# Batched spatial self-attention with residual, in split fp32r matmuls

A Trainium2 kernel in raw Bass, and a series of changes to it. Each change is traced through the code, then its result is given.

For each of four images the tensor engine projects q, k and v, and each product is built from fp32r high and low parts. A first pass of `scores` into `slot` gives row maxima (vector) and exponential sums (scalar), whose combined shift is stored as two extra rows of `q_b`. A second pass, `scores_t`, then yields normalised weights after one `Exp`; `weigh_v` accumulates them with v in the `acc` banks, and `finish` adds `bv` and x into `o_sb`. The work runs in eight units, two halves per image; each compute engine except gpsimd, and SP, loops over the first three images and runs the last one unrolled, while gpsimd loads and splits the later images. Counting semaphores are the ordering between engines, and several are primed so that the first waits pass.

## The reference

~~~python
import numpy as np
import jax
import jax.numpy as jnp
def _softmax(x, axis=-1):
    return jax.nn.softmax(x, axis=axis)
def _gelu(x):
    return jax.nn.gelu(x, approximate=True)
def _silu(x):
    return jax.nn.silu(x)
def _sigmoid(x):
    return jax.nn.sigmoid(x)
def _layernorm(x, axis=-1, eps=1e-05):
    m = jnp.mean(x, axis=axis, keepdims=True)
    v = jnp.var(x, axis=axis, keepdims=True)
    return (x - m) / jnp.sqrt(v + eps)
def _scatter_add(tgt, idx, src, axis=0):
    return tgt.at[idx].add(src)
def _segment_sum(src, seg, n):
    return jax.ops.segment_sum(src, seg, n)
kernel_name = 'mk_conv_seq_d1_conv_nchw512_r2_c1aab3'
def setup_inputs(seed: int=0):
    np.random.seed(seed)
    _w = jnp.asarray
    def _rec_inputs():
        import jax
        import jax.numpy as jnp
        _gk = jax.random.key(seed)
        x = 7.22e-05 + 1 * jax.random.normal(jax.random.fold_in(_gk, 1), (4, 256, 32, 32), jnp.float32)
        return x
    x = _rec_inputs()
    def _L0_conv_setup():
        import jax, jax.numpy as jnp
        import numpy as np
        C = 256
        CQK = C // 8
        key = jax.random.key(seed)
        ks = jax.random.split(key, 7)
        s = 0.02
        x = jax.random.normal(ks[0], (4, C, 32, 32), dtype=jnp.float32)
        Wq = jax.random.normal(ks[1], (CQK, C), dtype=jnp.float32) * s
        bq = jnp.zeros((CQK,), dtype=jnp.float32)
        Wk = jax.random.normal(ks[2], (CQK, C), dtype=jnp.float32) * s
        bk = jnp.zeros((CQK,), dtype=jnp.float32)
        Wv = jax.random.normal(ks[3], (C, C), dtype=jnp.float32) * s
        bv = jnp.zeros((C,), dtype=jnp.float32)
        return {'x': x, 'Wq': Wq, 'bq': bq, 'Wk': Wk, 'bk': bk, 'Wv': Wv, 'bv': bv}
    _L0_conv_all = _L0_conv_setup()
    _L0_conv_in = {k: v for k, v in _L0_conv_all.items() if k in ('Wq', 'bq', 'Wk', 'bk', 'Wv', 'bv')}
    del _L0_conv_all
    return {'x': x, 'L0_conv_Wq': _L0_conv_in['Wq'], 'L0_conv_bq': _L0_conv_in['bq'], 'L0_conv_Wk': _L0_conv_in['Wk'], 'L0_conv_bk': _L0_conv_in['bk'], 'L0_conv_Wv': _L0_conv_in['Wv'], 'L0_conv_bv': _L0_conv_in['bv']}
def reference(x, L0_conv_Wq, L0_conv_bq, L0_conv_Wk, L0_conv_bk, L0_conv_Wv, L0_conv_bv):
    import jax
    import jax.numpy as jnp
    def _L0_conv_ref(x, Wq, bq, Wk, bk, Wv, bv):
        import jax, jax.numpy as jnp
        import numpy as np
        C = 256
        CQK = C // 8
        B, Cc, W, H = x.shape
        N = W * H
        xf = x.reshape(B, Cc, N)
        q = jnp.einsum('oc,bcn->bon', Wq, xf) + bq[None, :, None]
        k = jnp.einsum('oc,bcn->bon', Wk, xf) + bk[None, :, None]
        v = jnp.einsum('oc,bcn->bon', Wv, xf) + bv[None, :, None]
        scores = jnp.einsum('bqi,bqj->bij', q, k)
        attn = jax.nn.softmax(scores, axis=-1)
        out = jnp.einsum('bcj,bij->bci', v, attn)
        return out.reshape(B, Cc, W, H) + x
    def _gn(v, G=32, eps=1e-05):
        B_, C_, H_, W_ = v.shape
        g = v.reshape(B_, G, C_ // G, H_, W_)
        m = jnp.mean(g, axis=(2, 3, 4), keepdims=True)
        s = jnp.var(g, axis=(2, 3, 4), keepdims=True)
        return ((g - m) / jnp.sqrt(s + eps)).reshape(v.shape)
    def _ln_c(v, eps=1e-06):
        m = jnp.mean(v, axis=1, keepdims=True)
        s = jnp.var(v, axis=1, keepdims=True)
        return (v - m) / jnp.sqrt(s + eps)
    def _ln_t(v, eps=1e-05):
        m = jnp.mean(v, axis=-1, keepdims=True)
        s = jnp.var(v, axis=-1, keepdims=True)
        return (v - m) / jnp.sqrt(s + eps)
    def _to_tokens(v):
        B_, C_, H_, W_ = v.shape
        return v.reshape(B_, C_, H_ * W_).transpose(0, 2, 1)
    def _from_tokens(t, like):
        B_, C_, H_, W_ = like.shape
        return t.transpose(0, 2, 1).reshape(B_, C_, H_, W_)
    x = _L0_conv_ref(x, L0_conv_Wq, L0_conv_bq, L0_conv_Wk, L0_conv_bk, L0_conv_Wv, L0_conv_bv)
    return x
_drawn_inputs = setup_inputs
def setup_inputs(seed=0):
    import zlib
    import numpy as np
    out = dict(_drawn_inputs(seed))
    spreads = {'L0_conv_bq': (0.0, 0.8), 'L0_conv_bk': (0.0, 0.8), 'L0_conv_bv': (0.0, 0.1)}
    factors = {'L0_conv_Wq': 4.268, 'L0_conv_Wk': 4.042, 'L0_conv_Wv': 3.241}
    for name, (base, spread) in spreads.items():
        noise = np.random.default_rng([zlib.crc32(name.encode()), seed]).standard_normal(out[name].shape)
        drawn = base * np.exp(spread * noise) if base else spread * noise
        out[name] = jnp.asarray(drawn.astype(out[name].dtype))
    for name, factor in factors.items():
        out[name] = (out[name] * factor).astype(out[name].dtype)
    return out
~~~

## The kernel

This version passes the check below.

~~~python
from contextlib import ExitStack
import concourse.bass as bass
from concourse import mybir
def nonlocal_attention(nc, x, wqk_t, bias_qk, wv_t, bv, out):
    fp32 = mybir.dt.float32
    fp32r = mybir.dt.float32r
    ALU = mybir.AluOpType
    ACT = mybir.ActivationFunctionType
    AX = mybir.AxisListType
    P = 128
    BATCH, C, N = x.shape
    CQK = C // 8
    CT = C // P
    HALF = N // 2
    JT = N // P
    TH = JT // 2
    PER = 2 * JT
    RING = 4
    SHIFT = 3 * CQK
    K_A = SHIFT
    K_B = SHIFT + 2
    DMA = 16
    HI, LO = 0, 1
    x_v = x.rearrange("b (t p) n -> b p t n", p=P)
    out_v = out.rearrange("b (t p) n -> b p t n", p=P)
    ctx = ExitStack()
    with ctx:
        def sb(name, shape, dt=fp32):
            return ctx.enter_context(nc.sbuf_tensor(name, shape, dt))
        def sem(name):
            return ctx.enter_context(nc.semaphore(name))
        x_sb = sb("x_sb", [P, BATCH, CT, N])
        x_hi = sb("x_hi", [P, CT, N], fp32r)
        x_lo = sb("x_lo", [P, CT, N], fp32r)
        wqk = sb("wqk", [P, CT, P])
        wqk_hi = sb("wqk_hi", [P, CT, P], fp32r)
        wqk_lo = sb("wqk_lo", [P, CT, P], fp32r)
        wv = sb("wv", [P, CT, C])
        wv_hi = sb("wv_hi", [P, CT, C], fp32r)
        wv_lo = sb("wv_lo", [P, CT, C], fp32r)
        bias = sb("bias", [P, 1])
        lo_rows = sb("lo_rows", [P, 1])
        lo_bias = sb("lo_bias", [P, 1])
        bv_sb = sb("bv_sb", [P, CT])
        eye = sb("eye", [P, P])
        eye_r = sb("eye_r", [P, P], fp32r)
        ones = sb("ones", [P, N])
        qk_cut = sb("qk_cut", [P, N], fp32r)
        qk_parts = sb("qk_parts", [P, N], fp32r)
        q_a = sb("q_a", [P, N], fp32r)
        k_a = sb("k_a", [P, N], fp32r)
        q_b = sb("q_b", [P, N], fp32r)
        k_b = sb("k_b", [P, N], fp32r)
        v_hi = sb("v_hi", [P, JT, C], fp32r)
        v_lo = sb("v_lo", [P, JT, C], fp32r)
        dump = sb("dump", [P, 2, N])
        negmax = sb("negmax", [P, JT])
        rowsum = sb("rowsum", [P, JT])
        logsum = sb("logsum", [P, JT])
        shift = sb("shift", [P, JT])
        shift_parts = sb("shift_parts", [P, JT, 2], fp32r)
        w_full = sb("w_full", [P, RING, HALF])
        w_hi = sb("w_hi", [P, RING, HALF], fp32r)
        w_lo = sb("w_lo", [P, RING, HALF], fp32r)
        o_sb = sb("o_sb", [P, 2, CT, HALF])
        acc = [ctx.enter_context(nc.psum_tensor(f"acc{c}", [P, HALF], fp32)) for c in range(CT)]
        st = [ctx.enter_context(nc.psum_tensor(f"st{i}", [P, HALF], fp32)) for i in range(2)]
        slot = [ctx.enter_context(nc.psum_tensor(f"slot{i}", [P, N], fp32)) for i in range(2)]
        x0_in = [sem("x0_in0"), sem("x0_in1")]
        x_in = sem("x_in")
        wqk_in = sem("wqk_in")
        wv_in = sem("wv_in")
        small_in = sem("small_in")
        consts = sem("consts")
        eye_made = sem("eye_made")
        wcut = sem("wcut")
        wsplit = sem("wsplit")
        x_cut = sem("x_cut")
        x_split = sem("x_split")
        qk_ready = sem("qk_ready")
        qk_cut_done = sem("qk_cut_done")
        qk_split = sem("qk_split")
        a_in = [sem("a_in0"), sem("a_in1")]
        qb_in = [sem("qb_in0"), sem("qb_in1")]
        kb_in = [sem("kb_in0"), sem("kb_in1")]
        scores_ready = sem("scores_ready")
        negmax_ready = sem("negmax_ready")
        rowsum_ready = sem("rowsum_ready")
        logsum_ready = sem("logsum_ready")
        shift_full = sem("shift_full")
        shift_cut = sem("shift_cut")
        shift_ready = sem("shift_ready")
        row_ready = sem("row_ready")
        row_put = sem("row_put")
        v_ready = sem("v_ready")
        v_cut = sem("v_cut")
        v_split = sem("v_split")
        st_ready = sem("st_ready")
        exp_done = sem("exp_done")
        w_cut = sem("w_cut")
        w_split = sem("w_split")
        av_done = sem("av_done")
        acc_read = sem("acc_read")
        out_sent = [sem("out_sent0"), sem("out_sent1")]
        sp_passed = sem("sp_passed")
        pool_passed = sem("pool_passed")
        PRE = RING
        def cols(h):
            return slice(h * HALF, (h + 1) * HALF)
        block = ctx.enter_context(nc.Block())
        @block.sync
        def _(sp):
            for h in range(2):
                sp.sem_inc(out_sent[h], 1)
            sp.dma_start(wqk[:, :, :], wqk_t.rearrange("(t p) m -> p t m", p=P)).then_inc(wqk_in, DMA)
            for h in range(2):
                sp.dma_start(x_sb[:, 0, :, cols(h)], x_v[0, :, :, cols(h)]).then_inc(x0_in[h], DMA)
            sp.dma_start(wv[:, :, :], wv_t.rearrange("(t p) m -> p t m", p=P)).then_inc(wv_in, DMA)
            def stack(dst, row, src_row, h, done):
                sp.dma_start(dst[row * CQK:(row + 1) * CQK, cols(h)].bitcast(fp32),
                             qk_parts[src_row * CQK:(src_row + 1) * CQK, cols(h)].bitcast(fp32)).then_inc(done, DMA)
            def q_stack(dst, h, done):
                for row, src in enumerate((0, 2, 0)):
                    stack(dst, row, src, h, done)
            def k_stack(dst, h, done):
                for row, src in enumerate((1, 1, 3)):
                    stack(dst, row, src, h, done)
            def wait(done, count):
                sp.wait_ge(done, count)
                sp.sem_inc(sp_passed, 1)
            def stacks_a(b, first):
                for h in range(2):
                    wait(qk_split, 2 * b + h + 1)
                    if h == 0 and not first:
                        wait(scores_ready, JT * b)
                    q_stack(q_a, h, a_in[h])
                    k_stack(k_a, h, a_in[h])
            stacks_a(0, True)
            for h in range(2):
                q_stack(q_b, h, qb_in[h])
                k_stack(k_b, h, kb_in[h])
            def send(b, h):
                wait(acc_read, 2 * (2 * b + h) + 3)
                sp.dma_start(out_v[b, :, :, cols(h)], o_sb[:, h, :, :]).then_inc(out_sent[h], DMA)
            with sp.Fori(0, BATCH - 1) as b:
                stacks_a(b + 1, False)
                wait(st_ready, PER * b + JT)
                q_stack(q_b, 0, qb_in[0])
                send(b, 0)
                wait(st_ready, PER * b + JT + TH)
                k_stack(k_b, 0, kb_in[0])
                wait(st_ready, PER * b + PER)
                k_stack(k_b, 1, kb_in[1])
                q_stack(q_b, 1, qb_in[1])
                send(b, 1)
            send(BATCH - 1, 0)
            send(BATCH - 1, 1)
            for h in range(2):
                sp.wait_ge(out_sent[h], DMA * BATCH + 1)
        @block.gpsimd
        def _(pool):
            pool.dma_start(bias[:, :], bias_qk).then_inc(small_in, DMA)
            pool.dma_start(bv_sb[:, :], bv).then_inc(small_in, DMA)
            nc.gpsimd.memset(eye[:, :], 0.0).then_inc(eye_made, 1)
            pool.wait_ge(eye_made, 1)
            nc.gpsimd.affine_select(out=eye[:, :], in_=eye[:, :], compare_op=ALU.not_equal, fill=1.0,
                                    base=0, pattern=[[-1, P]], channel_multiplier=1).then_inc(eye_made, 1)
            for b in range(1, BATCH):
                pool.dma_start(x_sb[:, b, :, :], x_v[b]).then_inc(x_in, DMA)
                pool.wait_ge(x_in, DMA * b)
            with pool.Fori(0, BATCH - 1) as b:
                for h in range(2):
                    if h == 0:
                        pool.wait_ge(v_ready, 2 * b + 2)
                        pool.sem_inc(pool_passed, 1)
                    nc.gpsimd.tensor_copy(x_hi[:, :, cols(h)], x_sb[:, b + 1, :, cols(h)]).then_inc(x_cut, 1)
                for h in range(2):
                    pool.wait_ge(x_cut, 2 * b + h + 3)
                    pool.sem_inc(pool_passed, 1)
                    nc.gpsimd.tensor_tensor(x_lo[:, :, cols(h)], x_sb[:, b + 1, :, cols(h)],
                                            x_hi[:, :, cols(h)].bitcast(fp32), ALU.subtract).then_inc(x_split, 1)
        @block.scalar
        def _(act):
            act.preload_act_table_set("natural_log_exp_and_others")
            act.wait_ge(wqk_in, DMA)
            nc.scalar.activation(wqk_hi[:, :, :], wqk[:, :, :], ACT.Copy).then_inc(wcut, 1)
            for h in range(2):
                act.wait_ge(x0_in[h], DMA)
                nc.scalar.activation(x_hi[:, :, cols(h)], x_sb[:, 0, :, cols(h)], ACT.Copy).then_inc(x_cut, 1)
            act.wait_ge(wv_in, DMA)
            nc.scalar.activation(wv_hi[:, :, :], wv[:, :, :], ACT.Copy).then_inc(wcut, 1)
            act.wait_ge(eye_made, 2)
            nc.scalar.activation(eye_r[:, :], eye[:, :], ACT.Copy).then_inc(wcut, 1)
            act.wait_ge(consts, 3)
            nc.scalar.activation(k_b[SHIFT:K_B, :], ones[SHIFT:K_B, :], ACT.Copy).then_inc(wcut, 1)
            def cut_qk(b, h, first):
                act.wait_ge(qk_ready, 2 * b + h + 1)
                if first:
                    act.wait_ge(wsplit, 3)
                nc.scalar.activation(qk_cut[:, cols(h)], slot[h][:, 0:HALF], ACT.Identity,
                                     bias=lo_bias[:, :], scale=lo_rows[:, :]).then_inc(qk_cut_done, 1)
            def sum_exp(T, t):
                act.wait_ge(negmax_ready, T + 1)
                nc.scalar.activation(dump[:, t % 2, :], slot[(t + 1) % 2 if t < TH else t % 2][:, :], ACT.Exp,
                                     bias=negmax[:, t:t + 1], accum_out=rowsum[:, t:t + 1]).then_inc(rowsum_ready, 1)
            def log_sums(b, h):
                act.wait_ge(rowsum_ready, JT * b + TH * h + TH)
                nc.scalar.activation(logsum[:, TH * h:TH * h + TH], rowsum[:, TH * h:TH * h + TH],
                                     ACT.Ln).then_inc(logsum_ready, 1)
            def put_rows(b, h):
                act.wait_ge(row_ready, 2 * b + h + 1)
                nc.scalar.activation(q_b[SHIFT:K_B, cols(h)], slot[0][0:2, 0:HALF], ACT.Copy).then_inc(row_put, 1)
            def cut_v(b, g, first):
                act.wait_ge(v_ready, 2 * b + g + 1)
                if not first:
                    act.wait_ge(av_done, PRE + PER * (b - 1) + JT + TH * g + TH)
                nc.scalar.activation(v_hi[:, TH * g:TH * g + TH, :],
                                     slot[1][:, :].rearrange("p (j c) -> p j c", c=C), ACT.Copy).then_inc(v_cut, 1)
            def exp(n, j):
                act.wait_ge(st_ready, n + 1)
                act.wait_ge(w_split, n + 1)
                nc.scalar.activation(w_full[:, j % RING, :], st[j % 2][:, :], ACT.Exp).then_inc(exp_done, 1)
            for h in range(2):
                cut_qk(0, h, True)
            for t in range(TH):
                sum_exp(t, t)
            log_sums(0, 0)
            cut_v(0, 0, True)
            put_rows(0, 0)
            cut_v(0, 1, True)
            def unit(b, h, more):
                n = PER * b + JT * h
                nh = 1 - h
                nb = b + h
                scores = more or h == 0
                for j in range(JT):
                    exp(n + j, j)
                    if j < TH and scores:
                        sum_exp(JT * nb + TH * nh + j, TH * nh + j)
                    if j == TH - 1 and scores:
                        log_sums(nb, nh)
                    if h == 0 and more and j in (TH, TH + 1):
                        cut_qk(b + 1, j - TH, False)
                    if h == 1 and more and j == TH + 1:
                        cut_v(b + 1, 0, False)
                    if j == JT - 2 and scores:
                        put_rows(nb, nh)
                    if h == 1 and more and j == JT - 1:
                        cut_v(b + 1, 1, False)
            with act.Fori(0, BATCH - 1) as b:
                unit(b, 0, True)
                unit(b, 1, True)
            unit(BATCH - 1, 0, False)
            unit(BATCH - 1, 1, False)
        @block.vector
        def _(dve):
            dve.sem_inc(w_split, PRE)
            nc.vector.memset(lo_rows[0:2 * CQK, :], 0.0).then_inc(consts, 1)
            nc.vector.memset(lo_rows[2 * CQK:4 * CQK, :], 1.0).then_inc(consts, 1)
            nc.vector.memset(ones[SHIFT:SHIFT + 32, :], 1.0).then_inc(consts, 1)
            dve.wait_ge(wcut, 1)
            nc.vector.tensor_tensor(wqk_lo[:, :, :], wqk[:, :, :], wqk_hi[:, :, :].bitcast(fp32),
                                    ALU.subtract).then_inc(wsplit, 1)
            for h in range(2):
                dve.wait_ge(x_cut, h + 1)
                nc.vector.tensor_tensor(x_lo[:, :, cols(h)], x_sb[:, 0, :, cols(h)],
                                        x_hi[:, :, cols(h)].bitcast(fp32), ALU.subtract).then_inc(x_split, 1)
            dve.wait_ge(wcut, 2)
            nc.vector.tensor_tensor(wv_lo[:, :, :], wv[:, :, :], wv_hi[:, :, :].bitcast(fp32),
                                    ALU.subtract).then_inc(wsplit, 1)
            dve.wait_ge(small_in, 2 * DMA)
            dve.wait_ge(consts, 2)
            nc.vector.tensor_tensor(lo_bias[:, :], bias[:, :], lo_rows[:, :], ALU.mult).then_inc(wsplit, 1)
            def split_qk(b, h, first):
                dve.wait_ge(qk_cut_done, 2 * b + h + 1)
                if not first:
                    dve.wait_ge(qb_in[h], 3 * DMA * b)
                    dve.wait_ge(kb_in[h], 3 * DMA * b)
                nc.vector.scalar_tensor_tensor(out=qk_parts[:, cols(h)], in0=slot[h][:, 0:HALF], scalar=bias[:, :],
                                               in1=qk_cut[:, cols(h)].bitcast(fp32), op0=ALU.add, op1=ALU.subtract).then_inc(qk_split, 1)
            def row_max(T, t):
                dve.wait_ge(scores_ready, T + 1)
                nc.vector.tensor_reduce(out=negmax[:, t:t + 1], in_=slot[(t + 1) % 2 if t < TH else t % 2][:, :],
                                        op=ALU.max, axis=AX.X, negate=True).then_inc(negmax_ready, 1)
            def shifts(b, h, step):
                part = slice(TH * h, TH * h + TH)
                if step == 0:
                    dve.wait_ge(logsum_ready, 2 * b + h + 1)
                    nc.vector.tensor_tensor(shift[:, part], negmax[:, part], logsum[:, part],
                                            ALU.subtract).then_inc(shift_full, 1)
                elif step == 1:
                    dve.wait_ge(shift_full, 2 * b + h + 1)
                    nc.vector.tensor_copy(shift_parts[:, part, HI], shift[:, part]).then_inc(shift_cut, 1)
                else:
                    dve.wait_ge(shift_cut, 2 * b + h + 1)
                    nc.vector.tensor_tensor(shift_parts[:, part, LO], shift[:, part],
                                            shift_parts[:, part, HI].bitcast(fp32), ALU.subtract).then_inc(shift_ready, 1)
            def split_v(b, g):
                dve.wait_ge(v_cut, 2 * b + g + 1)
                part = slice(TH * g, TH * g + TH)
                nc.vector.tensor_tensor(v_lo[:, part, :], slot[1][:, :].rearrange("p (j c) -> p j c", c=C),
                                        v_hi[:, part, :].bitcast(fp32), ALU.subtract).then_inc(v_split, 1)
            def cut_w(n, j):
                dve.wait_ge(exp_done, n + 1)
                dve.wait_ge(av_done, n + 1)
                nc.vector.tensor_copy(w_hi[:, j % RING, :], w_full[:, j % RING, :]).then_inc(w_cut, 1)
            def split_w(n, j):
                dve.wait_ge(w_cut, n + 1)
                nc.vector.tensor_tensor(w_lo[:, j % RING, :], w_full[:, j % RING, :],
                                        w_hi[:, j % RING, :].bitcast(fp32), ALU.subtract).then_inc(w_split, 1)
            def finish(b, h, c):
                dve.wait_ge(av_done, PRE + PER * b + JT * h + JT)
                if c == 0:
                    dve.wait_ge(out_sent[h], DMA * b + 1)
                nc.vector.scalar_tensor_tensor(out=o_sb[:, h, c, :], in0=acc[c][:, :], scalar=bv_sb[:, c:c + 1],
                                               in1=x_sb[:, b, c, cols(h)], op0=ALU.add, op1=ALU.add).then_inc(acc_read, 1)
            for h in range(2):
                split_qk(0, h, True)
            for t in range(TH):
                row_max(t, t)
            for step in range(3):
                shifts(0, 0, step)
            split_v(0, 0)
            split_v(0, 1)
            def unit(b, h, more):
                n = PER * b + JT * h
                nh = 1 - h
                nb = b + h
                scores = more or h == 0
                for j in range(JT):
                    cut_w(n + j, j)
                    if j < TH and scores:
                        row_max(JT * nb + TH * nh + j, TH * nh + j)
                    split_w(n + j, j)
                    if h == 0 and more and j in (TH, TH + 1):
                        split_qk(b + 1, j - TH, False)
                    if h == 1 and more and j == TH + 1:
                        split_v(b + 1, 0)
                    if TH <= j < TH + 3 and scores:
                        shifts(nb, nh, j - TH)
                for c in range(CT):
                    finish(b, h, c)
                if h == 1 and more:
                    split_v(b + 1, 1)
            with dve.Fori(0, BATCH - 1) as b:
                unit(b, 0, True)
                unit(b, 1, True)
            unit(BATCH - 1, 0, False)
            unit(BATCH - 1, 1, False)
        @block.tensor
        def _(pe):
            pe.sem_inc(av_done, PRE)
            pe.sem_inc(acc_read, 1)
            def group(dst, terms):
                for i, (lhs, rhs) in enumerate(terms):
                    last = nc.tensor.matmul(dst, lhs, rhs, start=(i == 0), stop=(i == len(terms) - 1))
                return last
            def project_qk(b, h, first):
                if first:
                    pe.wait_ge(wsplit, 1)
                    pe.wait_ge(x_split, h + 1)
                else:
                    pe.wait_ge(x_split, 2 * b + h + 1)
                    pe.wait_ge(rowsum_ready, JT * (b - 1) + JT - 1 + h)
                terms = [(w[:, c, :], xs[:, c, cols(h)]) for c in range(CT)
                         for w, xs in ((wqk_hi, x_hi), (wqk_lo, x_hi), (wqk_hi, x_lo))]
                group(slot[h][:, 0:HALF], terms).then_inc(qk_ready, 1)
            def scores(T, t):
                dst = slot[(t + 1) % 2 if t < TH else t % 2]
                for h in range(2):
                    last = nc.tensor.matmul(dst[:, cols(h)], q_a[0:K_A, t * P:(t + 1) * P], k_a[0:K_A, cols(h)],
                                            start=True, stop=True)
                last.then_inc(scores_ready, 1)
            def project_v(b, g):
                for jj in range(TH):
                    px = slice((TH * g + jj) * P, (TH * g + jj + 1) * P)
                    terms = [(xs[:, c, px], w[:, c, :]) for c in range(CT)
                             for xs, w in ((x_hi, wv_hi), (x_hi, wv_lo), (x_lo, wv_hi))]
                    last = group(slot[1][:, jj * C:(jj + 1) * C], terms)
                last.then_inc(v_ready, 1)
            def rows(b, h, first):
                pe.wait_ge(shift_ready, 2 * b + h + 1)
                for t in range(TH):
                    last = nc.tensor.matmul(slot[0][0:2, t * P:(t + 1) * P], shift_parts[:, TH * h + t, :], eye_r[:, :],
                                            start=True, stop=True)
                last.then_inc(row_ready, 1)
            def scores_t(b, h, j):
                if j == 0:
                    pe.wait_ge(row_put, 2 * b + h + 1)
                    pe.wait_ge(qb_in[h], 3 * DMA * (b + 1))
                    if h == 0:
                        pe.wait_ge(kb_in[0], 3 * DMA * (b + 1))
                if j == TH and h == 0:
                    pe.wait_ge(kb_in[1], 3 * DMA * (b + 1))
                nc.tensor.matmul(st[j % 2][:, :], k_b[0:K_B, j * P:(j + 1) * P], q_b[0:K_B, cols(h)],
                                 start=True, stop=True).then_inc(st_ready, 1)
            def weigh_v(b, h, j):
                n = PER * b + JT * h + j
                r = j % RING
                if h == 0 and j in (0, TH):
                    pe.wait_ge(v_split, 2 * b + 1 + j // TH)
                pe.wait_ge(w_cut, n + 1)
                for c in range(CT):
                    ch = slice(c * P, (c + 1) * P)
                    for v in (v_hi, v_lo):
                        nc.tensor.matmul(acc[c][:, :], v[:, j, ch], w_hi[:, r, :],
                                         start=(j == 0 and v is v_hi), stop=False)
                pe.wait_ge(w_split, PRE + n + 1)
                for c in range(CT):
                    ch = slice(c * P, (c + 1) * P)
                    last = nc.tensor.matmul(acc[c][:, :], v_hi[:, j, ch], w_lo[:, r, :], start=False, stop=(j == JT - 1))
                last.then_inc(av_done, 1)
            for h in range(2):
                project_qk(0, h, True)
            for h in range(2):
                pe.wait_ge(a_in[h], 6 * DMA)
            pe.wait_ge(qk_split, 2)
            for t in range(TH):
                if t >= 2:
                    pe.wait_ge(rowsum_ready, t - 1)
                scores(t, t)
            pe.wait_ge(wsplit, 2)
            pe.wait_ge(rowsum_ready, TH - 1)
            project_v(0, 0)
            pe.wait_ge(wcut, 4)
            pe.wait_ge(rowsum_ready, TH)
            rows(0, 0, True)
            pe.wait_ge(v_split, 1)
            project_v(0, 1)
            for j in range(2):
                scores_t(0, 0, j)
            def unit(b, h, more):
                n = PER * b + JT * h
                nh = 1 - h
                nb = b + h
                has_scores = more or h == 0
                for j in range(JT):
                    if j < TH and has_scores:
                        T = JT * nb + TH * nh + j
                        if j == 0 and h == 0:
                            pe.wait_ge(row_put, 2 * b + 1)
                        elif j == 1 and h == 0:
                            pe.wait_ge(v_split, 2 * b + 2)
                        elif j == 0:
                            for half in range(2):
                                pe.wait_ge(a_in[half], 6 * DMA * (b + 2))
                            pe.wait_ge(qk_split, 2 * b + 4)
                        elif j == 1:
                            pe.wait_ge(row_put, 2 * b + 2)
                        else:
                            pe.wait_ge(rowsum_ready, T - 1)
                        scores(T, TH * nh + j)
                    if h == 0 and more and j in (TH, TH + 1):
                        project_qk(b + 1, j - TH, False)
                    if h == 1 and more and j == TH:
                        pe.wait_ge(rowsum_ready, JT * (b + 1) + TH - 1)
                        project_v(b + 1, 0)
                    if j == 0:
                        pe.wait_ge(acc_read, 2 * (2 * b + h) + 1)
                    weigh_v(b, h, j)
                    if j == JT - 2 and has_scores:
                        if h == 0 and more:
                            pe.wait_ge(qk_split, 2 * b + 3)
                        else:
                            pe.wait_ge(rowsum_ready, JT * nb + TH * nh + (TH if h else TH - 1))
                        rows(nb, nh, False)
                    if h == 1 and more and j == JT - 1:
                        pe.wait_ge(v_split, 2 * b + 3)
                        project_v(b + 1, 1)
                    ahead = j + 2
                    if ahead < JT or has_scores:
                        pe.wait_ge(exp_done, n + j + 1)
                        if ahead < JT:
                            scores_t(b, h, ahead)
                        else:
                            scores_t(nb, nh, ahead - JT)
            with pe.Fori(0, BATCH - 1) as b:
                unit(b, 0, True)
                unit(b, 1, True)
            unit(BATCH - 1, 0, False)
            unit(BATCH - 1, 1, False)
_OUT = (4, 256, 32, 32)
def kernel(x, L0_conv_Wq, L0_conv_bq, L0_conv_Wk, L0_conv_bk, L0_conv_Wv, L0_conv_bv):
    import numpy as np
    import concourse.bacc as bacc
    from concourse.bass_utils import run_bass_kernel_spmd
    x, wq, bq, wk, bk, wv, bv = (np.asarray(a) for a in (
        x, L0_conv_Wq, L0_conv_bq, L0_conv_Wk, L0_conv_bk, L0_conv_Wv, L0_conv_bv))
    images, channels = x.shape[:2]
    arrays = {
        "x": np.ascontiguousarray(x.reshape(images, channels, -1)),
        "wqk_t": np.ascontiguousarray(np.concatenate([wq, wk, wq, wk], axis=0).T),
        "bias_qk": np.ascontiguousarray(np.concatenate([bq, bk, bq, bk])[:, None]),
        "wv_t": np.ascontiguousarray(wv.T),
        "bv": np.ascontiguousarray(bv.reshape(-1, 128).T),
    }
    nc = bacc.Bacc("TRN2", target_bir_lowering=False, num_devices=1)
    args = [nc.dram_tensor(n, a.shape, mybir.dt.from_np(a.dtype), kind="ExternalInput").ap() for n, a in arrays.items()]
    out = nc.dram_tensor("out", arrays["x"].shape, mybir.dt.float32, kind="ExternalOutput").ap()
    nonlocal_attention(nc, *args, out)
    r = run_bass_kernel_spmd(nc, [arrays], core_ids=[0])
    return r.results[0]["out"].reshape(x.shape)
~~~

## The check

Each version is built for the chip and then run in the instruction-level simulator with its race detector on. The run must end, and the outputs must be finite and agree with the reference within bounds. A version can fail by a data race (a PSUM bank conflict among them), a semaphore race, a deadlock, NaN or inf, wrong values, a read of memory that it has not written, or a refusal by the build. The simulator fills memory that was never written with NaN and refuses most reads of bytes that still belong to an earlier tile.

## Change 1, to the kernel above

~~~diff
--- before.py
+++ after.py
@@ -45,7 +45,7 @@
         eye = sb("eye", [P, P])
         eye_r = sb("eye_r", [P, P], fp32r)
         ones = sb("ones", [P, N])
-        qk_cut = sb("qk_cut", [P, N], fp32r)
+        qk_cut = sb("qk_cut", [P, N])
         qk_parts = sb("qk_parts", [P, N], fp32r)
         q_a = sb("q_a", [P, N], fp32r)
         k_a = sb("k_a", [P, N], fp32r)
@@ -110,8 +110,6 @@
         block = ctx.enter_context(nc.Block())
         @block.sync
         def _(sp):
-            for h in range(2):
-                sp.sem_inc(out_sent[h], 1)
             sp.dma_start(wqk[:, :, :], wqk_t.rearrange("(t p) m -> p t m", p=P)).then_inc(wqk_in, DMA)
             for h in range(2):
                 sp.dma_start(x_sb[:, 0, :, cols(h)], x_v[0, :, :, cols(h)]).then_inc(x0_in[h], DMA)
@@ -140,7 +138,7 @@
                 q_stack(q_b, h, qb_in[h])
                 k_stack(k_b, h, kb_in[h])
             def send(b, h):
-                wait(acc_read, 2 * (2 * b + h) + 3)
+                wait(acc_read, 2 * (2 * b + h) + 2)
                 sp.dma_start(out_v[b, :, :, cols(h)], o_sb[:, h, :, :]).then_inc(out_sent[h], DMA)
             with sp.Fori(0, BATCH - 1) as b:
                 stacks_a(b + 1, False)
@@ -156,7 +154,7 @@
             send(BATCH - 1, 0)
             send(BATCH - 1, 1)
             for h in range(2):
-                sp.wait_ge(out_sent[h], DMA * BATCH + 1)
+                sp.wait_ge(out_sent[h], DMA * BATCH)
         @block.gpsimd
         def _(pool):
             pool.dma_start(bias[:, :], bias_qk).then_inc(small_in, DMA)
@@ -277,7 +275,7 @@
                     dve.wait_ge(qb_in[h], 3 * DMA * b)
                     dve.wait_ge(kb_in[h], 3 * DMA * b)
                 nc.vector.scalar_tensor_tensor(out=qk_parts[:, cols(h)], in0=slot[h][:, 0:HALF], scalar=bias[:, :],
-                                               in1=qk_cut[:, cols(h)].bitcast(fp32), op0=ALU.add, op1=ALU.subtract).then_inc(qk_split, 1)
+                                               in1=qk_cut[:, cols(h)], op0=ALU.add, op1=ALU.subtract).then_inc(qk_split, 1)
             def row_max(T, t):
                 dve.wait_ge(scores_ready, T + 1)
                 nc.vector.tensor_reduce(out=negmax[:, t:t + 1], in_=slot[(t + 1) % 2 if t < TH else t % 2][:, :],
@@ -311,7 +309,7 @@
             def finish(b, h, c):
                 dve.wait_ge(av_done, PRE + PER * b + JT * h + JT)
                 if c == 0:
-                    dve.wait_ge(out_sent[h], DMA * b + 1)
+                    dve.wait_ge(out_sent[h], DMA * b)
                 nc.vector.scalar_tensor_tensor(out=o_sb[:, h, c, :], in0=acc[c][:, :], scalar=bv_sb[:, c:c + 1],
                                                in1=x_sb[:, b, c, cols(h)], op0=ALU.add, op1=ALU.add).then_inc(acc_read, 1)
             for h in range(2):
@@ -350,7 +348,7 @@
         @block.tensor
         def _(pe):
             pe.sem_inc(av_done, PRE)
-            pe.sem_inc(acc_read, 1)
+            pe.sem_inc(acc_read, 2)
             def group(dst, terms):
                 for i, (lhs, rhs) in enumerate(terms):
                     last = nc.tensor.matmul(dst, lhs, rhs, start=(i == 0), stop=(i == len(terms) - 1))
@@ -387,11 +385,11 @@
             def scores_t(b, h, j):
                 if j == 0:
                     pe.wait_ge(row_put, 2 * b + h + 1)
-                    pe.wait_ge(qb_in[h], 3 * DMA * (b + 1))
+                    pe.wait_ge(qb_in[h], 2 * DMA * (b + 1))
                     if h == 0:
-                        pe.wait_ge(kb_in[0], 3 * DMA * (b + 1))
+                        pe.wait_ge(kb_in[0], 2 * DMA * (b + 1))
                 if j == TH and h == 0:
-                    pe.wait_ge(kb_in[1], 3 * DMA * (b + 1))
+                    pe.wait_ge(kb_in[1], 2 * DMA * (b + 1))
                 nc.tensor.matmul(st[j % 2][:, :], k_b[0:K_B, j * P:(j + 1) * P], q_b[0:K_B, cols(h)],
                                  start=True, stop=True).then_inc(st_ready, 1)
             def weigh_v(b, h, j):
@@ -402,6 +400,8 @@
                 pe.wait_ge(w_cut, n + 1)
                 for c in range(CT):
                     ch = slice(c * P, (c + 1) * P)
+                    if j == 0:
+                        pe.wait_ge(acc_read, 2 * (2 * b + h) + c + 1)
                     for v in (v_hi, v_lo):
                         nc.tensor.matmul(acc[c][:, :], v[:, j, ch], w_hi[:, r, :],
                                          start=(j == 0 and v is v_hi), stop=False)
@@ -456,7 +456,7 @@
                         pe.wait_ge(rowsum_ready, JT * (b + 1) + TH - 1)
                         project_v(b + 1, 0)
                     if j == 0:
-                        pe.wait_ge(acc_read, 2 * (2 * b + h) + 1)
+                        pe.wait_ge(acc_read, 2 * (2 * b + h))
                     weigh_v(b, h, j)
                     if j == JT - 2 and has_scores:
                         if h == 0 and more:
~~~

The change makes `qk_cut` plain fp32, drops the early `out_sent` increments, primes `acc_read` with 2, lowers several `acc_read`, `out_sent`, `qb_in` and `kb_in` thresholds, and adds per-bank `acc_read` waits in `weigh_v`. Two things are to be checked: whether `send` starts only after both `finish` writes to its half of `o_sb`, and whether `scores_t` reads `q_b` and `k_b` only after every stacking DMA has landed.

`finish` adds 1 to `acc_read` in each of its two calls per unit, and `pe.sem_inc(acc_read, 2)` starts the count at 2. `send(0, 0)` runs `wait(acc_read, 2 * (2 * b + h) + 2)`, which asks for 2, so the priming alone meets it and `o_sb` can be read before either write. SP reaches that wait only after `wait(st_ready, PER * b + JT)`, and `st_ready` rises only in `scores_t`, so the second place is met first.

`scores_t(0, 0, 0)` waits on `qb_in[0]` for `2 * DMA * (b + 1)`, which is 32. `q_stack(q_b, 0, qb_in[0])` issues three DMAs, one per entry of `(0, 2, 0)`, each adding 16 with no wait between them, 48 in all. The Trainium skill's page "DMA: Bandwidth & Descriptors" says that completion is not FIFO per issuing engine and that an intermediate value does not tell which bytes have landed. The first and second transfers make 32, and so do the second and third. The matmul reads `q_b[0:K_B, cols(h)]`, all three blocks of 32 rows, while one may still be unwritten: a semaphore race on `qb_in[0]`.

Verdict: it fails with a semaphore race.

Result: the version failed with a semaphore race.

~~~text
SemaphoreRace: PE (I-954) waits for semaphore $117 qb_in0 >= 32, which can be met by SP (I-72) (incremented it to 16), SP (I-73) (incremented it to 32) and also by SP (I-73) (incremented it to 32), SP (I-74) (incremented it to 48): on hardware the wait may pass after either.
~~~

## Change 2, to the kernel above

~~~diff
--- before.py
+++ after.py
@@ -45,7 +45,7 @@
         eye = sb("eye", [P, P])
         eye_r = sb("eye_r", [P, P], fp32r)
         ones = sb("ones", [P, N])
-        qk_cut = sb("qk_cut", [P, N], fp32r)
+        qk_cut = sb("qk_cut", [P, N])
         qk_parts = sb("qk_parts", [P, N], fp32r)
         q_a = sb("q_a", [P, N], fp32r)
         k_a = sb("k_a", [P, N], fp32r)
@@ -140,7 +140,7 @@
                 q_stack(q_b, h, qb_in[h])
                 k_stack(k_b, h, kb_in[h])
             def send(b, h):
-                wait(acc_read, 2 * (2 * b + h) + 3)
+                wait(acc_read, 2 * (2 * b + h) + 2)
                 sp.dma_start(out_v[b, :, :, cols(h)], o_sb[:, h, :, :]).then_inc(out_sent[h], DMA)
             with sp.Fori(0, BATCH - 1) as b:
                 stacks_a(b + 1, False)
@@ -156,7 +156,7 @@
             send(BATCH - 1, 0)
             send(BATCH - 1, 1)
             for h in range(2):
-                sp.wait_ge(out_sent[h], DMA * BATCH + 1)
+                sp.wait_ge(out_sent[h], DMA * BATCH)
         @block.gpsimd
         def _(pool):
             pool.dma_start(bias[:, :], bias_qk).then_inc(small_in, DMA)
@@ -277,7 +277,7 @@
                     dve.wait_ge(qb_in[h], 3 * DMA * b)
                     dve.wait_ge(kb_in[h], 3 * DMA * b)
                 nc.vector.scalar_tensor_tensor(out=qk_parts[:, cols(h)], in0=slot[h][:, 0:HALF], scalar=bias[:, :],
-                                               in1=qk_cut[:, cols(h)].bitcast(fp32), op0=ALU.add, op1=ALU.subtract).then_inc(qk_split, 1)
+                                               in1=qk_cut[:, cols(h)], op0=ALU.add, op1=ALU.subtract).then_inc(qk_split, 1)
             def row_max(T, t):
                 dve.wait_ge(scores_ready, T + 1)
                 nc.vector.tensor_reduce(out=negmax[:, t:t + 1], in_=slot[(t + 1) % 2 if t < TH else t % 2][:, :],
@@ -311,7 +311,7 @@
             def finish(b, h, c):
                 dve.wait_ge(av_done, PRE + PER * b + JT * h + JT)
                 if c == 0:
-                    dve.wait_ge(out_sent[h], DMA * b + 1)
+                    dve.wait_ge(out_sent[h], DMA * b)
                 nc.vector.scalar_tensor_tensor(out=o_sb[:, h, c, :], in0=acc[c][:, :], scalar=bv_sb[:, c:c + 1],
                                                in1=x_sb[:, b, c, cols(h)], op0=ALU.add, op1=ALU.add).then_inc(acc_read, 1)
             for h in range(2):
@@ -350,7 +350,6 @@
         @block.tensor
         def _(pe):
             pe.sem_inc(av_done, PRE)
-            pe.sem_inc(acc_read, 1)
             def group(dst, terms):
                 for i, (lhs, rhs) in enumerate(terms):
                     last = nc.tensor.matmul(dst, lhs, rhs, start=(i == 0), stop=(i == len(terms) - 1))
@@ -456,7 +455,7 @@
                         pe.wait_ge(rowsum_ready, JT * (b + 1) + TH - 1)
                         project_v(b + 1, 0)
                     if j == 0:
-                        pe.wait_ge(acc_read, 2 * (2 * b + h) + 1)
+                        pe.wait_ge(acc_read, 2 * (2 * b + h))
                     weigh_v(b, h, j)
                     if j == JT - 2 and has_scores:
                         if h == 0 and more:
~~~

The change makes `qk_cut` plain fp32, removes the early increment of `acc_read`, and lowers the `acc_read` and `out_sent` thresholds by one while the early `out_sent` increments stay. Two things are to be checked: whether each `out_sent` wait passes only once the transfers it stands for have fully landed, and whether `qk_parts` formed from the fp32 `qk_cut` keeps the scores accurate enough.

`sp.sem_inc(out_sent[h], 1)` still sets each count to 1, and each `send` adds 16, so the counts after images 0 to 3 are 17, 33, 49 and 65. `finish` now waits for `DMA * b`: 0, 16, 32 and 48. In the last unit `finish(3, 1, 0)` asks for 48, while `send(2, 1)` carries `out_sent[1]` from 33 to 49, so 15 of its 16 increments are enough.

The Trainium skill's page "DMA: Bandwidth & Descriptors" says that up to 16 engines finish independently and that only the full 16 means all data landed. One engine can still be reading `o_sb[:, 1, :, :]` when `finish` overwrites it. After `send(2, 1)` SP leaves its loop and issues only the last two sends, so no later stacking transfer covers it for the vector engine. This wait is a semaphore race.

For `qk_parts`, `cut_qk` now stores rows 64 to 127 unrounded, so the subtraction leaves zero there and the scores keep only the product of the rounded high parts. Values are compared after the run, which the race stops earlier.

Verdict: it fails with a semaphore race.

Result: the version failed with a semaphore race.

~~~text
SemaphoreRace: DVE (I-860) waits for semaphore $140 out_sent1 >= 48, which can be met part-way through SP (I-170) (incremented it to 49): on hardware the wait may pass before all of it has landed.
~~~

## Change 3, to the kernel above

This one passes the check and is taken as given; a later change starts from it.

~~~diff
--- before.py
+++ after.py
@@ -45,7 +45,7 @@
         eye = sb("eye", [P, P])
         eye_r = sb("eye_r", [P, P], fp32r)
         ones = sb("ones", [P, N])
-        qk_cut = sb("qk_cut", [P, N], fp32r)
+        qk_cut = sb("qk_cut", [P, N])
         qk_parts = sb("qk_parts", [P, N], fp32r)
         q_a = sb("q_a", [P, N], fp32r)
         k_a = sb("k_a", [P, N], fp32r)
@@ -110,8 +110,6 @@
         block = ctx.enter_context(nc.Block())
         @block.sync
         def _(sp):
-            for h in range(2):
-                sp.sem_inc(out_sent[h], 1)
             sp.dma_start(wqk[:, :, :], wqk_t.rearrange("(t p) m -> p t m", p=P)).then_inc(wqk_in, DMA)
             for h in range(2):
                 sp.dma_start(x_sb[:, 0, :, cols(h)], x_v[0, :, :, cols(h)]).then_inc(x0_in[h], DMA)
@@ -140,7 +138,7 @@
                 q_stack(q_b, h, qb_in[h])
                 k_stack(k_b, h, kb_in[h])
             def send(b, h):
-                wait(acc_read, 2 * (2 * b + h) + 3)
+                wait(acc_read, 2 * (2 * b + h) + 2)
                 sp.dma_start(out_v[b, :, :, cols(h)], o_sb[:, h, :, :]).then_inc(out_sent[h], DMA)
             with sp.Fori(0, BATCH - 1) as b:
                 stacks_a(b + 1, False)
@@ -156,7 +154,7 @@
             send(BATCH - 1, 0)
             send(BATCH - 1, 1)
             for h in range(2):
-                sp.wait_ge(out_sent[h], DMA * BATCH + 1)
+                sp.wait_ge(out_sent[h], DMA * BATCH)
         @block.gpsimd
         def _(pool):
             pool.dma_start(bias[:, :], bias_qk).then_inc(small_in, DMA)
@@ -277,7 +275,7 @@
                     dve.wait_ge(qb_in[h], 3 * DMA * b)
                     dve.wait_ge(kb_in[h], 3 * DMA * b)
                 nc.vector.scalar_tensor_tensor(out=qk_parts[:, cols(h)], in0=slot[h][:, 0:HALF], scalar=bias[:, :],
-                                               in1=qk_cut[:, cols(h)].bitcast(fp32), op0=ALU.add, op1=ALU.subtract).then_inc(qk_split, 1)
+                                               in1=qk_cut[:, cols(h)], op0=ALU.add, op1=ALU.subtract).then_inc(qk_split, 1)
             def row_max(T, t):
                 dve.wait_ge(scores_ready, T + 1)
                 nc.vector.tensor_reduce(out=negmax[:, t:t + 1], in_=slot[(t + 1) % 2 if t < TH else t % 2][:, :],
@@ -311,7 +309,7 @@
             def finish(b, h, c):
                 dve.wait_ge(av_done, PRE + PER * b + JT * h + JT)
                 if c == 0:
-                    dve.wait_ge(out_sent[h], DMA * b + 1)
+                    dve.wait_ge(out_sent[h], DMA * b)
                 nc.vector.scalar_tensor_tensor(out=o_sb[:, h, c, :], in0=acc[c][:, :], scalar=bv_sb[:, c:c + 1],
                                                in1=x_sb[:, b, c, cols(h)], op0=ALU.add, op1=ALU.add).then_inc(acc_read, 1)
             for h in range(2):
@@ -350,7 +348,6 @@
         @block.tensor
         def _(pe):
             pe.sem_inc(av_done, PRE)
-            pe.sem_inc(acc_read, 1)
             def group(dst, terms):
                 for i, (lhs, rhs) in enumerate(terms):
                     last = nc.tensor.matmul(dst, lhs, rhs, start=(i == 0), stop=(i == len(terms) - 1))
@@ -456,7 +453,7 @@
                         pe.wait_ge(rowsum_ready, JT * (b + 1) + TH - 1)
                         project_v(b + 1, 0)
                     if j == 0:
-                        pe.wait_ge(acc_read, 2 * (2 * b + h) + 1)
+                        pe.wait_ge(acc_read, 2 * (2 * b + h))
                     weigh_v(b, h, j)
                     if j == JT - 2 and has_scores:
                         if h == 0 and more:
~~~

## Change 4, to the kernel above

~~~diff
--- before.py
+++ after.py
@@ -350,7 +350,6 @@
         @block.tensor
         def _(pe):
             pe.sem_inc(av_done, PRE)
-            pe.sem_inc(acc_read, 1)
             def group(dst, terms):
                 for i, (lhs, rhs) in enumerate(terms):
                     last = nc.tensor.matmul(dst, lhs, rhs, start=(i == 0), stop=(i == len(terms) - 1))
~~~

The change removes the tensor engine's early `sem_inc(acc_read, 1)` and leaves every wait on `acc_read` as it was. Two things are to be checked: whether the `acc_read` wait before the first `weigh_v` can be met by increments that do not depend on that `weigh_v`, and whether the `acc_read` count in the last `send` is within the total that `finish` produces.

`acc_read` is now raised only by `finish`. Before the first `weigh_v`, with b = 0, h = 0 and j = 0, the tensor engine runs `pe.wait_ge(acc_read, 2 * (2 * b + h) + 1)`, which asks for 1. `finish(0, 0, 0)` waits for `av_done` at `PRE + PER * b + JT * h + JT`, which is 12. Priming gives 4 and each `weigh_v` adds 1, so all eight `weigh_v` calls of that unit must come before the first increment of `acc_read`.

The engines stop as follows. The tensor engine has issued four `scores` in the prologue and a fifth at j = 0, so `scores_ready` is 5 when it halts at the `acc_read` wait. The vector engine passes j = 0, then at j = 1 `row_max(5, 5)` needs `scores_ready` at 6. The sixth `scores` lies behind the halted wait, and `finish` lies behind that `row_max`. The circle is closed.

The last `send` holds a second fault: `send(3, 1)` asks for 2 * 7 + 3 = 17, while eight units of two `finish` calls give 16. It lies at the end of the program, so the first unit's circle is met first.

Verdict: it deadlocks.

Result: the version deadlocked.

~~~text
DeadlockException: Deadlock detected!
simulate(): machine quiescent with 9 timeline(s) still parked — deadlock:
  Core 0: DVE waits for PE, PE waits for DVE.
  The program has branches, so an instruction said to be still to come may never run.
  Core 0: DVE is stuck at I-556 (TensorReduce, kernel.py:283): scores_ready (Sem121) is 5 and must be >= 6. PE I-969 (Matmult, kernel.py:370) adds 1 on each pass of its loop, and PE is stuck in that loop at I-975; 11 more instructions would add to it.
  Core 0: PE is stuck at I-975 (EventSemaphore, just before kernel.py:405): acc_read (Sem138) is 0 and must be >= 1. DVE I-641 (TensorScalarPtr, kernel.py:315) would add 1, but comes 44 instructions after I-556, where DVE is stuck; 7 more instructions would add to it.
[cut]
~~~

## Change 5, on top of change 3

~~~diff
--- before.py
+++ after.py
@@ -110,19 +110,21 @@
         block = ctx.enter_context(nc.Block())
         @block.sync
         def _(sp):
+            for h in range(2):
+                sp.sem_inc(out_sent[h], 1)
             sp.dma_start(wqk[:, :, :], wqk_t.rearrange("(t p) m -> p t m", p=P)).then_inc(wqk_in, DMA)
             for h in range(2):
                 sp.dma_start(x_sb[:, 0, :, cols(h)], x_v[0, :, :, cols(h)]).then_inc(x0_in[h], DMA)
             sp.dma_start(wv[:, :, :], wv_t.rearrange("(t p) m -> p t m", p=P)).then_inc(wv_in, DMA)
-            def stack(dst, row, src_row, h, done):
-                sp.dma_start(dst[row * CQK:(row + 1) * CQK, cols(h)].bitcast(fp32),
-                             qk_parts[src_row * CQK:(src_row + 1) * CQK, cols(h)].bitcast(fp32)).then_inc(done, DMA)
+            def stack(dst, row, src_row, n, h, done):
+                sp.dma_start(dst[row * CQK:(row + n) * CQK, cols(h)].bitcast(fp32),
+                             qk_parts[src_row * CQK:(src_row + n) * CQK, cols(h)].bitcast(fp32)).then_inc(done, DMA)
             def q_stack(dst, h, done):
-                for row, src in enumerate((0, 2, 0)):
-                    stack(dst, row, src, h, done)
+                stack(dst, 0, 0, 2, h, done)
+                stack(dst, 2, 0, 1, h, done)
             def k_stack(dst, h, done):
-                for row, src in enumerate((1, 1, 3)):
-                    stack(dst, row, src, h, done)
+                stack(dst, 0, 2, 1, h, done)
+                stack(dst, 1, 2, 2, h, done)
             def wait(done, count):
                 sp.wait_ge(done, count)
                 sp.sem_inc(sp_passed, 1)
@@ -138,7 +140,7 @@
                 q_stack(q_b, h, qb_in[h])
                 k_stack(k_b, h, kb_in[h])
             def send(b, h):
-                wait(acc_read, 2 * (2 * b + h) + 2)
+                wait(acc_read, 2 * (2 * b + h) + 4)
                 sp.dma_start(out_v[b, :, :, cols(h)], o_sb[:, h, :, :]).then_inc(out_sent[h], DMA)
             with sp.Fori(0, BATCH - 1) as b:
                 stacks_a(b + 1, False)
~~~

The change restores the early `out_sent` increments, rebuilds `q_stack` and `k_stack` from two DMAs each with new source rows, and raises the `acc_read` threshold in `send` by two. Two things are to be checked: whether the `a_in`, `qb_in` and `kb_in` thresholds match the increments the stacks now produce, and whether the rows copied from `qk_parts` pair the query and key parts the scores need.

`q_stack` and `k_stack` now issue two DMAs each, so `stacks_a(0, True)` adds 4 * 16 = 64 to each `a_in[h]`. The tensor engine's prologue still runs `pe.wait_ge(a_in[h], 6 * DMA)`, which asks for 96. More increments come only from `stacks_a(b + 1, False)`, whose first wait is `qk_split` at 3. The prologue's two `split_qk` calls give 2, and the third stands in the vector engine's first unit, behind `row_max(0, 0)`, which waits for `scores_ready` at 1. The first `scores` follows the `a_in` wait. Tensor waits for SP, SP for vector, vector for tensor: a deadlock before any score exists. `qb_in` and `kb_in` fall short likewise, 32 against 48.

The rows are wrong too. `qk_parts` holds q high, k high, q low and k low in blocks of 32. `q_a` becomes q high, k high, q high, and `k_a` becomes q low, q low, k low, so no q-high by k-high term remains. The last `send` also asks for 18 of the 16 increments that `finish` makes. Both lie behind the prologue's halt.

Verdict: it deadlocks.

Result: the version deadlocked.

~~~text
DeadlockException: Deadlock detected!
simulate(): machine quiescent with 26 timeline(s) still parked — deadlock:
  core 0 I-190: parked on SemWait { wait: SyncWait { sync_type: semaphore, id: 130, ant_name: Some("v_ready"), wait_mode: sem_ge_reg, wait_value: None, wait_reg: Some("Pool_tmp_187") }, receive_overhead_ns: 8 }
  core 0 I-241: parked on DeviceAcquire { device: Engine { engine: Activation, component: WAIT_STAGE }, role: OTHER, parts: DeviceParts { mask: 65535, mode: 0 } }
  core 0 I-241: parked on SemWait { wait: SyncWait { sync_type: semaphore, id: 122, ant_name: Some("negmax_ready"), wait_mode: sem_ge_imm, wait_value: Some(1), wait_reg: None }, receive_overhead_ns: 8 }
  core 0 I-243: parked on DeviceAcquire { device: Engine { engine: Activation, component: WAIT_STAGE }, role: OTHER, parts: DeviceParts { mask: 65535, mode: 0 } }
[cut]
~~~

## Change 6, to the kernel above

~~~diff
--- before.py
+++ after.py
@@ -456,7 +456,7 @@
                         pe.wait_ge(rowsum_ready, JT * (b + 1) + TH - 1)
                         project_v(b + 1, 0)
                     if j == 0:
-                        pe.wait_ge(acc_read, 2 * (2 * b + h) + 1)
+                        pe.wait_ge(acc_read, 2 * (2 * b + h))
                     weigh_v(b, h, j)
                     if j == JT - 2 and has_scores:
                         if h == 0 and more:
~~~

The change lowers by one the `acc_read` threshold that the tensor engine waits for before the first `weigh_v` of a unit, leaving the early `acc_read` increment in place. Two things are to be checked: whether the previous unit's `finish` has read `acc[1]` before a `start` matmul overwrites it, and whether the `w_cut` wait in `weigh_v` orders that matmul after both `finish` calls.

`pe.sem_inc(acc_read, 1)` starts the count at 1, and each `finish` adds 1. For the second unit, b = 0 and h = 1, the tensor engine now waits for 2, which is met by the priming and `finish(0, 0, 0)`. `finish(0, 0, 1)`, the reader of `acc[1]`, need not have run. This wait alone therefore no longer protects `acc[1]`; for unit 0 the threshold is 0 and no earlier reader exists.

Every matmul into `acc` stands after `pe.wait_ge(w_cut, n + 1)` in `weigh_v`. In the second unit n = 8, so it needs 9. Each `cut_w` adds 1 and the first unit holds eight, so the ninth is `cut_w(8, 0)`, which the vector program places after both `finish` calls. The Trainium skill's page "PSUM — Partial Sum Buffer" says that the VectorE queue is strict FIFO, so the reads of `finish(0, 0, 1)` go through the engine ahead of `cut_w(8, 0)`, whose increment fires on its completion. As n rises by 8 per unit, the same order holds in all later units, across the loop edge too. Both `acc` banks have been read before a `start` matmul touches them.

Verdict: it passes the check.

Result: the version passed the check.
